# A change to a kernel

A Trainium2 kernel in Tile. Each change is traced through the code before it is run; then its result is given, and at the end why.

## The kernel

This version passes the check below. Lines that stand in the diff are not repeated here, as marked.

~~~python
from contextlib import ExitStack
import concourse.bass as bass
import concourse.tile as tile
from concourse import mybir
from concourse.masks import make_identity
from concourse._compat import with_exitstack
F32 = mybir.dt.float32
FR = mybir.dt.float32r
AF = mybir.ActivationFunctionType
ALU = mybir.AluOpType
ET = mybir.EngineType
AX = mybir.AxisListType
PSUM = bass.MemoryType.PSUM
X_A11, X_A12, X_A22, X_S1, X_S2, X_S3, X_S4 = range(7)
W_B11, W_B22, W_B21, W_T1, W_T2, W_T3, W_T4 = range(7)
PROD = {
    1: (X_A11, W_B11),
    2: (X_A12, W_B21),
    3: (X_S4, W_B22),
    4: (X_A22, W_T4),
    5: (X_S1, W_T1),
    6: (X_S2, W_T2),
    7: (X_S3, W_T3),
}
@with_exitstack
def kernel_body(
    ctx: ExitStack,
    tc: tile.TileContext,
    x: bass.AP,
    cx: bass.AP,
    Wq: bass.AP,
    bq: bass.AP,
    Wk: bass.AP,
    bk: bass.AP,
    Wv: bass.AP,
    bv: bass.AP,
    w_router: bass.AP,
    w_gating: bass.AP,
    w_gate: bass.AP,
    w_up: bass.AP,
    w_down: bass.AP,
    out: bass.AP,
):
    nc = tc.nc
    P = 128
    B, TQ, D = x.shape
    TK = cx.shape[1]
    E, _, FF = w_gate.shape
    KC = D // P
    NJ = FF // (2 * P)
    NT = B * TQ
    KT = 125
    NK = TK // KT
    G = 4
    GT = G * TQ
    NH = 2
    HT = NT // NH
    HB = B // NH
    N = HT // 2
    NTT = HT // P
    SCALE = 1.0 / 16.0
    EPS = 1e-5
    out_f = out.rearrange("b t d -> (b t) d")
    cpool = ctx.enter_context(tc.tile_pool(name="const", bufs=1))
    fpool = ctx.enter_context(tc.tile_pool(name="ffn", bufs=2))
    apool = ctx.enter_context(tc.tile_pool(name="attn", bufs=2))
    spool = ctx.enter_context(tc.tile_pool(name="small", bufs=3))
    pspool = ctx.enter_context(tc.tile_pool(name="ps", bufs=1, space=PSUM))
    def f(t):
        return t.bitcast(F32)
    def psum(tag, name):
        return pspool.tile([P, 512], F32, tag=tag, name=name)
    TAGS_ALL = ["a", "A", "B", "C", "D0", "D1", "D2", "D3"]
    tags = {"list": TAGS_ALL, "n": 0}
    def psa(shape, name):
        t = psum(tags["list"][tags["n"] % len(tags["list"])], name)
        tags["n"] += 1
        n = 1
        for s in shape[1:]:
            n *= s
        v = t[: shape[0], :n]
        if len(shape) == 3:
            v = v.rearrange("p (a b) -> p a b", a=shape[1])
        return v
    ident = cpool.tile([P, P], F32, name="ident")
    make_identity(nc, ident)
    nhalf = cpool.tile([P, G], F32, name="nhalf")
    nc.vector.memset(nhalf, -0.5)
    xs_hi = [cpool.tile([P, N], FR, name=f"xs_hi{i}") for i in range(7)]
    xs_lo = [cpool.tile([P, N], FR, name=f"xs_lo{i}") for i in range(7)]
    x1T = cpool.tile([P, KC, HT], F32, name="x1T")
    acc = [cpool.tile([P, D], F32, name=f"acc{t}") for t in range(NT // P)]
    cw = cpool.tile([P, NT // P, E], F32, name="cw")
    wv_sb = cpool.tile([P, KC, D], F32, name="wv_sb")
    m_sb = cpool.tile([P, KC, D], F32, name="m_sb")
    r_sb = cpool.tile([P, KC], F32, name="r_sb")
    bv_b = cpool.tile([P, D], F32, name="bv_b")
    v_b = cpool.tile([P, D], F32, name="v_b")
    bqk_b = cpool.tile([P, 1], F32, name="bqk_b")
    wr = cpool.tile([P, KC, 2 * E], F32, name="wr")
    xg = {}
    ctxs = {}
    def load_x(g):
# ... lines 104 to 129 stand in the diff
                for i in range(KC):
# ... lines 131 to 140 stand in the diff
                nc.tensor.matmul(
# ... lines 142 to 148 stand in the diff
                nc.tensor.matmul(
                    ps[:, i : i + 1], wT[:, 1, j, i * P : (i + 1) * P], bb[:, 0, j : j + 1],
# ... lines 151 to 158 stand in the diff
                ps[:, :D], bkb[:, j, :], wT[:, 0, j, :], start=(j == 0), stop=(j == KC - 1)
            )
        nc.vector.tensor_copy(v_b, ps[:, :D])
        ps = psa([P, 1], "ps_bqk")
        for j in range(KC):
            nc.tensor.matmul(
# ... lines 165 to 215 stand in the diff
                    ps, m_sb[:, k, m * P : (m + 1) * P], xnT[:, k, :],
# ... lines 217 to 269 stand in the diff
            for c in range(NK):
                nc.tensor.matmul(
                    ps[:, k, :], ct[:, c, k * P : (k + 1) * P], pT[:, c, :],
# ... lines 273 to 282 stand in the diff
        )
        t0 = b * TQ
        while t0 < (b + 1) * TQ:
            tt, p0 = divmod(t0, P)
# ... lines 287 to 344 stand in the diff
        nc.vector.reduce_sum(ps_, pr, axis=AX.X)
        nc.vector.tensor_scalar_add(ps_, ps_, 1e-9)
        nc.vector.reciprocal(ps_, ps_)
        nc.vector.tensor_mul(
            cw[:, h * NTT : (h + 1) * NTT, :], pr, ps_.unsqueeze(2).to_broadcast([P, NTT, E])
        )
    steps = [(h, e, j, m) for h in range(NH) for e in range(E) for j in range(NJ) for m in range(2)]
    wts = {}
    wds = {}
    raws = {}
    def load_raw(n):
        if n >= len(steps) or n in raws:
            return
        h, e, j, m = steps[n]
        src = (w_gate, w_up)[m]
        fs = slice(2 * j * P, (2 * j + 2) * P)
        raw = fpool.tile([P, 4, P], F32, tag="raw", name=f"raw{n}", bufs=4)
        nc.sync.dma_start(
            raw.rearrange("p (k s) f -> p k (s f)", k=KC),
            src[e, :, fs].rearrange("(k p) f -> p k f", p=P),
        )
        rd = None
        if m == 1:
            rd = fpool.tile([P, 2, D], F32, tag="rawd", name=f"rawd{n}", bufs=2)
            nc.sync.dma_start(rd, w_down[e, fs, :].rearrange("(s p) d -> p s d", p=P))
        raws[n] = (raw, rd)
    def load_t(n):
        if n >= len(steps):
            return
        load_raw(n)
        raw = raws[n][0]
        b12, b11, b22, b21 = (raw[:, i, :] for i in range(4))
        tt = fpool.tile([P, 4, P], F32, tag="tt", name=f"tt{n}", bufs=2)
        t1, t2, t3, t4 = (tt[:, i, :] for i in range(4))
        nc.gpsimd.tensor_sub(t1, b12, b11)
        nc.gpsimd.tensor_sub(t3, b22, b12)
        nc.gpsimd.tensor_sub(t2, b22, t1)
        nc.gpsimd.tensor_sub(t4, b21, t2)
        hi = fpool.tile([P, 7, P], FR, tag="whi", name=f"whi{n}", bufs=3)
        lo = fpool.tile([P, 7, P], FR, tag="wlo", name=f"wlo{n}", bufs=3)
        wts[n] = (hi, lo)
        tts[n] = tt
    def wparts(n):
        return ((slice(0, 3), raws[n][0][:, 1:4]), (slice(3, 7), tts[n]))
    def load_hi(n, part):
        if n < len(steps):
            d, w = wparts(n)[part]
            nc.scalar.copy(wts[n][0][:, d], w)
    def load_lo(n):
        if n < len(steps) and n not in ready:
            ready.add(n)
            for d, w in wparts(n):
                nc.gpsimd.tensor_sub(wts[n][1][:, d], w, f(wts[n][0][:, d]))
    ready = set()
    tts = {}
    def load_d(n):
        rd = raws[n][1]
        dhi = fpool.tile([P, 2, D], FR, tag="dhi", name=f"dhi{n}", bufs=2)
        dlo = fpool.tile([P, 2, D], FR, tag="dlo", name=f"dlo{n}", bufs=2)
        nc.scalar.copy(dhi, rd)
        nc.gpsimd.tensor_sub(dlo, rd, f(dhi))
        wds[n] = (dhi, dlo)
    PASSES = ((0, 0), (0, 1), (1, 0))
    downs = []
    banks = {}
    done = {}
    def down_group():
        n, h, e, fi, t, hs, first, last = downs.pop(0)
        if (h, e) not in banks:
            banks[(h, e)] = {}
# ... lines 415 to 420 stand in the diff
            nc.tensor.matmul(
                pd, hs[a][:, t * P : (t + 1) * P], wds[n][w][:, fi, :],
                start=(opening and s == 0), stop=(last and s == 2), skip_group_check=True,
            )
        if last:
            done.setdefault(t // 2, []).append((h, e, t, pd))
    def gather(bank):
        if len(done.get(bank, ())) < min(2, NTT - 2 * bank):
            return
        for h, e, t, pd in done.pop(bank):
            tt = h * NTT + t
            nc.vector.scalar_tensor_tensor(
                acc[tt], pd, cw[:, tt, e : e + 1], acc[tt], op0=ALU.mult, op1=ALU.add
            )
            if e == E - 1:
                nc.sync.dma_start(out_f[tt * P : (tt + 1) * P, :], acc[tt])
    def prod(n, ps, i, start, stop):
        xi, wi = PROD[i]
        for s, (w, a) in enumerate(PASSES):
            nc.tensor.matmul(
                ps, wts[n][w][:, wi, :], (xs_hi, xs_lo)[a][xi],
# ... lines 442 to 457 stand in the diff
    def finish(*names):
# ... lines 459 to 465 stand in the diff
        load_t(n + 2)
        load_lo(n + 1)
        if up:
            hid = [
                (
                    fpool.tile([P, HT], FR, tag="hhi", name=f"hhi{n}_{F}", bufs=4),
                    fpool.tile([P, HT], FR, tag="hlo", name=f"hlo{n}_{F}", bufs=4),
# ... lines 473 to 553 stand in the diff
            order += [(0, t) for t in T_OF[1]] + [(0, 3)]
            order += [(1, t) for t in T_OF[0]] + [(1, 3)]
            seen = set()
            for F, t in order:
# ... lines 558 to 613 stand in the diff
            gather(bank)
_INS = [
    "x", "ctx_1024", "L0_xattn_Wq", "L0_xattn_bq", "L0_xattn_Wk", "L0_xattn_bk", "L0_xattn_Wv",
    "L0_xattn_bv", "L0_ffn_w_router", "L0_ffn_w_gating", "L0_ffn_w_gate", "L0_ffn_w_up",
    "L0_ffn_w_down",
]
_OUTS = [((16, 112, 256), "float32")]
def kernel(**inputs):
    import numpy as _np
    import concourse.bacc as _bacc
    import concourse.tile as _tile
    from concourse import mybir as _mybir
    from concourse.bass_utils import run_bass_kernel_spmd as _run
    nc = _bacc.Bacc("TRN2", target_bir_lowering=False, num_devices=1)
    arrays, args = {}, []
    for name in _INS:
        a = _np.ascontiguousarray(inputs[name])
        arrays[f"in_{name}_dram"] = a
        args.append(
            nc.dram_tensor(
                f"in_{name}_dram", a.shape, _mybir.dt.from_np(a.dtype), kind="ExternalInput"
            ).ap()
        )
    for i, (shape, dtype) in enumerate(_OUTS):
        dt = _mybir.dt.from_np(_np.dtype(dtype))
        args.append(nc.dram_tensor(f"out_{i}_dram", shape, dt, kind="ExternalOutput").ap())
    with _tile.TileContext(nc) as tc:
        kernel_body(tc, *args)
    r = _run(nc, [arrays], core_ids=[0])
    got = tuple(r.results[0][f"out_{i}_dram"] for i in range(len(_OUTS)))
    return got[0]
~~~

## The check

Each version is built for the chip and then run in the instruction-level simulator with its race detector on. The run must end, and the outputs must be finite and agree with the reference within bounds. A version can fail by a data race, a semaphore race, a deadlock, NaN or inf, wrong values, a read of memory that it has not written, or a refusal by the build. The simulator fills memory that was never written with NaN and refuses most reads of bytes that still belong to an earlier tile. Tile gives a tile its slot at its first write; tiles of one tag take their slots in the order in which the code first writes them, while other ready work may be reordered; a deadlock over slots is found when the kernel is built. The race detector takes semaphore waits and drains, with what follows from them, as order. Queue order serves between TensorE's matmuls and transposes, except in the row-tile case below; on another engine it does not order a compute instruction's write after an earlier compute instruction's read, whatever the distance. It also counts as data races, when nothing orders them, two engines on one PSUM bank and 32-partition quadrant, reads included; two matmuls from different row tiles of one tiling mode into one bank and quadrant; and two Pool instructions in which different Q7 cores both read or both write the same 16 partitions, the cores being counted from each operand's start partition. A wait on an engine's compute instruction covers its earlier compute instructions. Most reads of SBUF or PSUM bytes last written under another tensor's name are refused, padding included.

## Change 1, to the kernel above

~~~diff
--- before.py
+++ after.py
@@ -104,26 +104,25 @@
         t = apool.tile([TQ, G, D], F32, tag="xg", name=f"xg{g}")
         nc.sync.dma_start(t, x[g * G : (g + 1) * G].rearrange("b t d -> t b d"))
         xg[g] = t
-    def load_ctx(b):
-        t = apool.tile([KT, NK, D], F32, tag="ctx", name=f"ctx{b}", bufs=3)
+    def load_ctx(b, pool=apool, tag="ctx", bufs=2):
+        t = pool.tile([KT, NK, D], F32, tag=tag, name=f"ctx{b}", bufs=bufs)
         nc.sync.dma_start(t, cx[b].rearrange("(c p) d -> p c d", p=KT))
         ctxs[b] = t
-    def setup():
-        load_x(0)
-        wn = fpool.tile([P, 2, KC, D], F32, tag="hhi", name="wn", bufs=4)
-        wT = fpool.tile([P, 2, KC, D], F32, tag="hlo", name="wT", bufs=4)
+    wn = fpool.tile([P, 2, KC, D], F32, tag="hhi", name="wn", bufs=4)
+    wT = fpool.tile([P, 2, KC, D], F32, tag="hlo", name="wT", bufs=4)
+    bb = spool.tile([P, 2, KC], F32, tag="bb", name="bb", bufs=1)
+    bkb = cpool.tile([P, KC, P], F32, name="bkb")
+    def load_weights():
         nc.scalar.dma_start(wn[:, 0], Wq.rearrange("(c p) d -> p c d", p=P))
         nc.scalar.dma_start(wn[:, 1], Wk.rearrange("(c p) d -> p c d", p=P))
-        bb = spool.tile([P, 2, KC], F32, tag="bb", name="bb", bufs=1)
         with nc.allow_non_contiguous_dma(reason="bias columns"):
             nc.scalar.dma_start(bb[:, 0], bq.rearrange("(c p) -> p c", p=P))
             nc.scalar.dma_start(bb[:, 1], bk.rearrange("(c p) -> p c", p=P))
-        load_ctx(0)
-        load_ctx(1)
         nc.scalar.dma_start(bv_b, bv.rearrange("(o d) -> o d", o=1).to_broadcast([P, D]))
         nc.scalar.dma_start(wv_sb, Wv.rearrange("(c p) d -> p c d", p=P))
         nc.scalar.dma_start(wr[:, :, :E], w_router.rearrange("(c p) e -> p c e", p=P))
         nc.scalar.dma_start(wr[:, :, E:], w_gating.rearrange("(c p) e -> p c e", p=P))
+    def turn_weights():
         for s in range(2):
             for j in range(KC):
                 ps = psa([P, D], f"ps_w{s}{j}")
@@ -131,10 +130,8 @@
                     nc.tensor.transpose(
                         ps[:, i * P : (i + 1) * P], wn[:, s, i, j * P : (j + 1) * P], ident
                     )
-                if j == 0:
-                    nc.vector.tensor_copy(wT[:, s, j, :], ps)
-                else:
-                    nc.scalar.copy(wT[:, s, j, :], ps)
+                nc.scalar.copy(wT[:, s, j, :], ps)
+    def join_weights():
         for i in range(KC):
             ps = psa([P, D], f"ps_m{i}")
             for j in range(KC):
@@ -142,7 +139,9 @@
                     ps, wT[:, 0, j, i * P : (i + 1) * P], wT[:, 1, j, :],
                     start=(j == 0), stop=(j == KC - 1),
                 )
-            nc.vector.tensor_copy(m_sb[:, i, :], ps)
+            nc.scalar.copy(m_sb[:, i, :], ps)
+    def join_biases():
+        nc.vector.tensor_copy(bkb, bb[:, 1, :].unsqueeze(2).to_broadcast([P, KC, P]))
         ps = psa([P, KC], "ps_r")
         for i in range(KC):
             for j in range(KC):
@@ -151,8 +150,6 @@
                     start=(j == 0), stop=(j == KC - 1),
                 )
         nc.vector.tensor_copy(r_sb, ps)
-        bkb = apool.tile([P, KC, P], F32, tag="junk", name="bkb", bufs=1)
-        nc.vector.tensor_copy(bkb, bb[:, 1, :].unsqueeze(2).to_broadcast([P, KC, P]))
         ps = psa([P, D + 1], "ps_vb")
         for j in range(KC):
             nc.tensor.matmul(
@@ -165,51 +162,49 @@
                 ps, bkb[:, j, :], bb[:, 0, j : j + 1], start=(j == 0), stop=(j == KC - 1)
             )
         nc.vector.tensor_copy(bqk_b, ps)
-    def layernorm_stats(src, n, nm):
-        st = spool.tile([TQ, n, nc.vector.BN_STATS_DIM], F32, tag=f"st{n}", name=f"st{nm}")
-        mv = spool.tile([TQ, n, nc.vector.BN_AGGR_DIM], F32, tag=f"mv{n}", name=f"mv{nm}")
-        for i in range(n):
-            nc.vector.bn_stats(st[:, i, :], src(i))
-            nc.vector.bn_aggr(mv[:, i, :], st[:, i, :])
-        rs = spool.tile([TQ, n], F32, tag=f"rs{n}", name=f"rs{nm}")
-        nc.vector.tensor_scalar_add(rs, mv[:, :, 1], EPS)
-        nc.gpsimd.tensor_tensor(rs, rs, nhalf[:TQ, :n], op=ALU.pow)
-        return mv, rs
     qkT = {}
     cs = {}
     def attn_group(g):
-        if g + 1 < B // G:
-            load_x(g + 1)
         xt = xg[g]
-        mv, rs = layernorm_stats(lambda i: xt[:, i, :], G, f"a{g}")
+        st = spool.tile([TQ, G, nc.vector.BN_STATS_DIM], F32, tag="st4", name=f"sta{g}", bufs=2)
+        mv = spool.tile([TQ, G, nc.vector.BN_AGGR_DIM], F32, tag="mv4", name=f"mva{g}", bufs=2)
+        rs = spool.tile([TQ, G], F32, tag="rs4", name=f"rsa{g}", bufs=2)
+        for i in range(G):
+            if i % 2 == 0:
+                yield "rest", 1
+            nc.vector.bn_stats(st[:, i, :], xt[:, i, :])
+            nc.vector.bn_aggr(mv[:, i, :], st[:, i, :])
+        nc.vector.tensor_scalar_add(rs, mv[:, :, 1], EPS)
+        nc.gpsimd.tensor_tensor(rs, rs, nhalf[:TQ, :G], op=ALU.pow)
         xn = apool.tile([TQ, G, D], F32, tag="xn", name=f"xn{g}", bufs=1)
         for i in range(G):
+            if i % 2 == 0:
+                yield "rest", 1
             nc.vector.tensor_scalar(
                 xn[:, i, :], xt[:, i, :], mv[:, i, 0:1], rs[:, i : i + 1],
                 op0=ALU.subtract, op1=ALU.mult,
             )
+            nc.gpsimd.tensor_add(xt[:, i, :], xt[:, i, :], bv_b[:TQ])
         xnT = apool.tile([P, KC, GT], F32, tag="xnT", name=f"xnT{g}", bufs=1)
+        c = spool.tile([TQ, G], F32, tag="c", name=f"c{g}", bufs=2)
+        junk = apool.tile([TQ, D], F32, tag="junk", name=f"junk{g}", bufs=1)
         for k in range(KC):
-            yield
+            yield "end", 0
             ps = psa([P, GT], f"ps_xT{g}_{k}")
             for i in range(G):
                 nc.tensor.transpose(
                     ps[:, i * TQ : (i + 1) * TQ], xn[:, i, k * P : (k + 1) * P], ident[:TQ, :TQ]
                 )
             nc.scalar.copy(xnT[:, k, :], ps)
-        c = spool.tile([TQ, G], F32, tag="c", name=f"c{g}", bufs=2)
-        junk = apool.tile([TQ, D], F32, tag="junk", name=f"junk{g}", bufs=1)
-        for i in range(G):
-            nc.vector.tensor_tensor_reduce(
-                out=junk, in0=xn[:, i, :], in1=v_b[:TQ], scale=1.0, scalar=0.0,
-                op0=ALU.mult, op1=ALU.add, accum_out=c[:, i : i + 1],
-            )
-            nc.gpsimd.tensor_add(xt[:, i, :], xt[:, i, :], bv_b[:TQ])
+            for i in range(2 * k, 2 * k + 2):
+                nc.vector.tensor_tensor_reduce(
+                    out=junk, in0=xn[:, i, :], in1=v_b[:TQ], scale=1.0, scalar=0.0,
+                    op0=ALU.mult, op1=ALU.add, accum_out=c[:, i : i + 1],
+                )
         nc.vector.tensor_scalar(c, c, bqk_b[:TQ], None, op0=ALU.add)
-        cs[g] = c
         qk = apool.tile([P, KC, GT], F32, tag="qkT", name=f"qkT{g}")
         for m in range(KC):
-            yield
+            yield "end", 0
             ps = psa([P, GT], f"ps_qk{g}_{m}")
             for k in range(KC):
                 nc.tensor.matmul(
@@ -217,53 +212,53 @@
                     start=(k == 0), stop=(k == KC - 1),
                 )
             nc.scalar.activation(qk[:, m, :], ps, AF.Identity, bias=r_sb[:, m : m + 1])
+        cs[g] = c
         qkT[g] = qk
-    def attn_batch(b):
+    def attn_batch(b, spread):
         g, i = divmod(b, G)
-        for bb in (b + 1, b + 2):
-            if bb < B and bb not in ctxs:
-                load_ctx(bb)
         ct = ctxs[b]
         ctT = apool.tile([P, KC, TK], F32, tag="ctT", name=f"ctT{b}")
         for k in range(KC):
-            yield
+            yield "mid", k
             ps = psa([P, TK], f"ps_cT{b}_{k}")
             for c in range(NK):
                 nc.tensor.transpose(
                     ps[:, c * KT : (c + 1) * KT], ct[:, c, k * P : (k + 1) * P], ident[:KT, :KT]
                 )
-            if k == 0:
+            if k == 0 or spread:
                 nc.scalar.copy(ctT[:, k, :], ps)
             else:
                 nc.vector.tensor_copy(ctT[:, k, :], ps)
-        yield
-        while g not in qkT:
-            yield
+        yield "end", 1
         sc = psa([TQ, TK], f"ps_s{b}")
         for k in range(KC):
             nc.tensor.matmul(
                 sc, qkT[g][:, k, i * TQ : (i + 1) * TQ], ctT[:, k, :],
                 start=(k == 0), stop=(k == KC - 1),
             )
+        if spread:
+            yield "head", 0
         mx = spool.tile([TQ, 1], F32, tag="mx", name=f"mx{b}")
         nc.vector.reduce_max(mx, sc, axis=AX.X)
         cb = cs[g][:, i : i + 1]
         nc.vector.tensor_scalar(mx, mx, cb, None, op0=ALU.add)
         nb = spool.tile([TQ, 1], F32, tag="nb", name=f"nb{b}")
         nc.vector.tensor_scalar(nb, cb, mx, SCALE, op0=ALU.subtract, op1=ALU.mult)
-        yield
+        yield "act", 0
         p = apool.tile([TQ, TK], F32, tag="p", name=f"p{b}")
         l = spool.tile([TQ, 1], F32, tag="l", name=f"l{b}")
         nc.scalar.activation(p, sc, AF.Exp, bias=nb, scale=SCALE, accum_out=l)
-        yield
+        yield "end", 0
         pT = apool.tile([KT, NK, TQ], F32, tag="pT", name=f"pT{b}")
         ps = psa([KT, NK, TQ], f"ps_pT{b}")
         for c in range(NK):
             nc.tensor.transpose(ps[:, c, :], p[:, c * KT : (c + 1) * KT], ident[:TQ, :TQ])
-        nc.vector.tensor_copy(pT, ps)
+        if spread:
+            yield "act", 1
+        nc.scalar.copy(pT, ps)
         rl = spool.tile([TQ, 1], F32, tag="rl", name=f"rl{b}")
         nc.vector.reciprocal(rl, l)
-        yield
+        yield "mid", 1
         aT = apool.tile([P, KC, TQ], F32, tag="aT", name=f"aT{b}", bufs=1)
         ps = psa([P, KC, TQ], f"ps_aT{b}")
         for k in range(KC):
@@ -273,10 +268,12 @@
                     start=(c == 0), stop=(c == NK - 1),
                 )
         nc.scalar.copy(aT, ps)
-        yield
+        yield "mid", 0
         po = psa([TQ, D], f"ps_o{b}")
         for k in range(KC):
             nc.tensor.matmul(po, aT[:, k, :], wv_sb[:, k, :], start=(k == 0), stop=(k == KC - 1))
+        if spread:
+            yield "tail", 0
         x1 = apool.tile([TQ, D], F32, tag="x1", name=f"x1_{b}", bufs=2)
         nc.vector.scalar_tensor_tensor(
             x1, po, rl, xg[g][:, i, :], op0=ALU.mult, op1=ALU.add
@@ -287,58 +284,54 @@
             n = min(P - p0, (b + 1) * TQ - t0)
             nc.sync.dma_start(acc[tt][p0 : p0 + n, :], x1[t0 - b * TQ : t0 - b * TQ + n, :])
             t0 += n
-        mv, rs = layernorm_stats(lambda _: x1, 1, f"b{b}")
+        st = spool.tile([TQ, nc.vector.BN_STATS_DIM], F32, tag="st1", name=f"stb{b}")
+        mv = spool.tile([TQ, nc.vector.BN_AGGR_DIM], F32, tag="mv1", name=f"mvb{b}")
+        nc.vector.bn_stats(st, x1)
+        nc.vector.bn_aggr(mv, st)
+        rs = spool.tile([TQ, 1], F32, tag="rs1", name=f"rsb{b}")
+        nc.vector.tensor_scalar_add(rs, mv[:, 1:2], EPS)
+        nc.gpsimd.tensor_tensor(rs, rs, nhalf[:TQ, :1], op=ALU.pow)
+        yield "rest", 1
         x1n = apool.tile([TQ, D], F32, tag="x1n", name=f"x1n{b}", bufs=1)
-        nc.vector.tensor_scalar(
-            x1n, x1, mv[:, 0, 0:1], rs, op0=ALU.subtract, op1=ALU.mult
-        )
-        yield
+        nc.vector.tensor_scalar(x1n, x1, mv[:, 0:1], rs, op0=ALU.subtract, op1=ALU.mult)
+        yield "mid", 1
         ps = psa([P, KC, TQ], f"ps_x1T{b}")
         for k in range(KC):
             nc.tensor.transpose(ps[:, k, :], x1n[:, k * P : (k + 1) * P], ident[:TQ, :TQ])
         cols = slice((b % HB) * TQ, (b % HB + 1) * TQ)
         nc.scalar.copy(x1T[:, :, cols], ps)
-    def pieces(c0, c1):
-        n = c1 - c0
-        a11, a12 = (x1T[:, k, c0:c1] for k in range(KC))
-        a21, a22 = (x1T[:, k, N + c0 : N + c1] for k in range(KC))
-        s = [
-            fpool.tile([P, N], F32, tag="s", name=f"sx{c0}_{i}", bufs=10)[:, :n] for i in range(4)
-        ]
-        nc.vector.tensor_add(s[0], a21, a22)
-        nc.gpsimd.tensor_sub(s[2], a11, a21)
-        nc.vector.tensor_sub(s[1], s[0], a11)
-        nc.vector.tensor_sub(s[3], a12, s[1])
-        src = (a11, a12, a22, s[0], s[1], s[2], s[3])
-        for i in (0, 4, 3, 1, 5, 2, 6):
-            nc.scalar.copy(xs_hi[i][:, c0:c1], src[i])
-            eng = nc.vector if i in (0, 3, 1, 6) else nc.gpsimd
-            eng.tensor_sub(xs_lo[i][:, c0:c1], src[i], f(xs_hi[i][:, c0:c1]))
-    def route(h):
-        lgT = apool.tile([2 * E, HT], F32, tag="xnT", name=f"lgT{h}", bufs=1)
-        for s in range(2):
-            ps = psa([2 * E, N], f"ps_lg{h}_{s}")
-            for k in range(KC):
-                nc.tensor.matmul(
-                    ps, wr[:, k, :], x1T[:, k, s * N : (s + 1) * N],
-                    start=(k == 0), stop=(k == KC - 1),
-                )
-            nc.scalar.copy(lgT[:, s * N : (s + 1) * N], ps)
-        yield
-        ps = psa([P, NTT, 2 * E], f"ps_lgt{h}")
-        for j in range(NTT):
-            nc.tensor.transpose(ps[:, j, :], lgT[:, j * P : (j + 1) * P], ident[: 2 * E, : 2 * E])
+    def blocks_of_x(c0, c1):
+        return [x1T[:, k, s * N + c0 : s * N + c1] for s in range(2) for k in range(KC)]
+    def split_x(i, src, c0, c1, eng):
+        nc.scalar.copy(xs_hi[i][:, c0:c1], src)
+        eng.tensor_sub(xs_lo[i][:, c0:c1], src, f(xs_hi[i][:, c0:c1]))
+    def logits(h, ps, j):
+        for k in range(KC):
+            nc.tensor.matmul(
+                ps[:, j, :], x1T[:, k, j * P : (j + 1) * P], wr[:, k, :],
+                start=(k == 0), stop=(k == KC - 1),
+            )
+    def route(h, ps=None):
+        if ps is None:
+            yield "mid", None
+            ps = psa([P, NTT, 2 * E], f"ps_lg{h}")
+            for j in range(NTT):
+                logits(h, ps, j)
+            yield "rest", 1
         lg = spool.tile([P, NTT, 2, E], F32, tag="lg", name=f"lg{h}", bufs=1)
         nc.vector.tensor_copy(lg, ps.rearrange("p j (s e) -> p j s e", s=2))
         mx = spool.tile([P, NTT, 2], F32, tag="lmx", name=f"lmx{h}", bufs=1)
         nc.vector.reduce_max(mx, lg, axis=AX.X)
         nc.vector.tensor_sub(lg, lg, mx.unsqueeze(3).to_broadcast([P, NTT, 2, E]))
+        yield "act", 0
         nc.scalar.activation(lg[:, :, 0, :], lg[:, :, 0, :], AF.Exp)
         nc.scalar.activation(lg[:, :, 1, :], lg[:, :, 1, :], AF.Exp, scale=10.0)
+        yield "rest", 1
         sm = spool.tile([P, NTT, 2], F32, tag="lsm", name=f"lsm{h}", bufs=1)
         nc.vector.reduce_sum(sm, lg, axis=AX.X)
         nc.vector.reciprocal(sm, sm)
         nc.vector.tensor_mul(lg, lg, sm.unsqueeze(3).to_broadcast([P, NTT, 2, E]))
+        yield "rest", 1
         pr = spool.tile([P, NTT, E], F32, tag="lpr", name=f"lpr{h}", bufs=1)
         nc.vector.tensor_mul(pr, lg[:, :, 0, :], lg[:, :, 1, :])
         ps_ = spool.tile([P, NTT], F32, tag="lps", name=f"lps{h}", bufs=1)
@@ -415,6 +408,7 @@
         bk_ = banks[(h, e)]
         opening = t // 2 not in bk_
         if opening:
+            gather(t // 2)
             bk_[t // 2] = psum(f"D{t // 2}", f"pd{h}_{e}_{t // 2}")
         pd = bk_[t // 2][:, (t % 2) * D : (t % 2 + 1) * D]
         for s, (a, w) in enumerate(PASSES):
@@ -442,16 +436,24 @@
                 start=(start and s == 0), stop=(stop and s == 2), skip_group_check=True,
             )
     KEEP = 6
-    AHEAD = 2
+    def unwritten(d):
+        n, _, _, fi, t = d[:5]
+        halves = ((0,), (0, 1), (1,))[(t > 2) + (t > 3)]
+        return n == newest[0] and any(f"hlo{T}{1 - fi}" in carry for T in halves)
+    newest = [None]
+    owed = [0]
     def fill(k):
-        for _ in range(k):
-            if len(downs) > KEEP:
-                down_group()
+        owed[0] += k
+        while owed[0] and len(downs) > KEEP and not unwritten(downs[0]):
+            down_group()
+            owed[0] -= 1
+        if len(downs) <= KEEP:
+            owed[0] = 0
     sg = {}
     def tmp(tag, n, bufs=1):
         return fpool.tile([P, N], F32, tag=tag, name=f"{tag}_{n}", bufs=bufs)
     def silu(n, blk, src):
-        s = tmp("s", f"{n}s", 10) if blk == (0, 0) else src
+        s = tmp("s", f"{n}s", 11) if blk == (0, 0) else src
         nc.scalar.activation(s, src, AF.Silu)
         sg[blk] = s
     carry = {}
@@ -459,7 +461,31 @@
         for name in names:
             if name in carry:
                 carry.pop(name)()
-    def step(n):
+    def parts(hid, blk):
+        T, F = blk
+        return [t[:, T * N : (T + 1) * N] for t in hid[F]]
+    def keep_hidden(hid, blk):
+        hi, lo = parts(hid, blk)
+        s = sg[blk]
+        nc.scalar.copy(hi, s)
+        carry["hlo%d%d" % blk] = lambda: nc.vector.tensor_sub(lo, s, f(hi))
+    def put_off(hid, blk, src):
+        s = sg[blk]
+        hi, lo = parts(hid, blk)
+        carry["hf%d%d" % blk] = lambda: nc.vector.tensor_mul(s, s, src)
+        carry["hhi%d%d" % blk] = lambda: nc.scalar.copy(hi, s)
+        carry["hlo%d%d" % blk] = lambda: nc.vector.tensor_sub(lo, s, f(hi))
+    waiting = []
+    def offer(place, kind):
+        for it in waiting:
+            if it[1][0] == place and it[1][1] in (kind, None):
+                it[1] = next(it[0], None)
+                if it[1] is None:
+                    waiting.remove(it)
+                return
+    def background(gen):
+        waiting.append([gen, next(gen)])
+    def step(n, new_x=None):
         h, e, j, m = steps[n]
         up = m == 1
         load_raw(n + 3)
@@ -473,81 +499,77 @@
                 )
                 for F in range(2)
             ]
-        def part(i, blk):
-            T, F = blk
-            return hid[F][i][:, T * N : (T + 1) * N]
-        def hf(blk, src):
-            nc.vector.tensor_mul(sg[blk], sg[blk], src)
-        def hhi(blk):
-            nc.scalar.copy(part(0, blk), sg[blk])
-        def hlo(blk, s=None):
-            nc.vector.tensor_sub(part(1, blk), sg[blk] if s is None else s, f(part(0, blk)))
+        def product(ps, i, start, stop):
+            prod(n, ps, i, start, stop)
+            if new_x:
+                new_x(i)
         pa, pb, pc = (psum(t, f"p{t}{n}")[:, :N] for t in "ABC")
         finish("hf10", "hf01")
         if up:
+            finish("hlo11")
             gather(1)
-        prod(n, pa, 1, True, False)
+        offer("head", m)
+        product(pa, 1, True, False)
         v1 = tmp("v1", n, 2)
         nc.scalar.copy(v1, pa)
         finish("silu01", "hhi10", "hhi01")
-        prod(n, pb, 6, True, False)
-        w16 = tmp("s", f"{n}w", 10)
+        offer("act", m)
+        product(pb, 6, True, False)
+        w16 = tmp("s", f"{n}w", 11)
         nc.vector.tensor_add(w16, v1, pb)
-        finish("hlo11", "hlo10")
         if up:
+            finish("hlo10")
+            offer("rest", m)
             gather(2)
+        else:
+            finish("hlo00", "hlo01")
         load_hi(n + 2, 0)
-        prod(n, pc, 5, True, False)
+        product(pc, 5, True, False)
         fill(1)
-        prod(n, pa, 2, False, True)
+        product(pa, 2, False, True)
         if up:
-            hf((0, 0), pa)
+            nc.vector.tensor_mul(sg[(0, 0)], sg[(0, 0)], pa)
             load_hi(n + 2, 1)
             load_d(n)
         else:
             silu(n, (0, 0), pa)
             gather(3)
             load_hi(n + 2, 1)
-        prod(n, pb, 7, False, False)
-        u3 = tmp("s", f"{n}u", 10)
+        product(pb, 7, False, False)
+        u3 = tmp("s", f"{n}u", 11)
         nc.vector.tensor_add(u3, v1, pb)
         c22 = u3
         nc.vector.tensor_add(c22, u3, pc)
+        fill(2)
+        offer("mid", m)
+        fill(1)
         if up:
-            hhi((0, 0))
-            hlo((0, 0))
-        fill(2)
-        background()
-        fill(1)
-        if not up:
+            keep_hidden(hid, (0, 0))
+        else:
             gather(0)
             silu(n, (1, 1), c22)
-        prod(n, pb, 4, False, True)
-        c21 = tmp("s", f"{n}c", 10)
+        product(pb, 4, False, True)
+        c21 = tmp("s", f"{n}c", 11)
         nc.vector.tensor_add(c21, v1, pb)
         if up:
-            hf((1, 1), c22)
-            hhi((1, 1))
+            nc.vector.tensor_mul(sg[(1, 1)], sg[(1, 1)], c22)
+            keep_hidden(hid, (1, 1))
         else:
             silu(n, (1, 0), c21)
-            finish("hlo01")
+            offer("tail", m)
         fill(2)
-        prod(n, pc, 3, False, True)
+        product(pc, 3, False, True)
         c12 = w16
         nc.vector.tensor_add(c12, w16, pc)
         fill(1)
+        offer("end", m)
         if up:
-            b11, b10, b01 = sg[(1, 1)], sg[(1, 0)], sg[(0, 1)]
-            def mul_hi(blk, s, src):
-                carry["hf%d%d" % blk] = lambda: nc.vector.tensor_mul(s, s, src)
-                carry["hhi%d%d" % blk] = lambda: nc.scalar.copy(part(0, blk), s)
-                carry["hlo%d%d" % blk] = lambda: hlo(blk, s)
-            mul_hi((1, 0), b10, c21)
-            mul_hi((0, 1), b01, c12)
-            carry["hlo11"] = lambda: hlo((1, 1), b11)
+            for blk, src in (((1, 0), c21), ((0, 1), c12)):
+                put_off(hid, blk, src)
         else:
             carry["silu01"] = lambda: silu(n, (0, 1), c12)
-        if m == 1:
+        if up:
+            newest[0] = n
             T_OF = (range(0, 3), range(4, NTT), range(3, 4))
             order = [(0, t) for t in T_OF[0]]
             order += [(1, t) for t in T_OF[1]]
@@ -558,56 +580,130 @@
                 last = j == NJ - 1 and t in seen
                 seen.add(t)
                 downs.append((n, h, e, 1 - F, t, hid[F], j == 0, last))
-    setup()
-    def attn_first(upto, window):
-        todo = []
-        for b in range(upto):
-            if b % G == 2 and b + 2 < upto:
-                todo.append(attn_group(b // G + 1))
-            todo.append(attn_batch(b))
-        live = [attn_group(0)]
-        while todo or live:
-            while todo and len(live) < window:
-                live.append(todo.pop(0))
-            for it in list(live):
-                if next(it, "end") == "end":
-                    live.remove(it)
-    attn_first(HB, 4)
-    for n in range(2):
-        load_t(n)
-        load_hi(n, 0)
-        load_hi(n, 1)
-    load_lo(0)
-    for c in range(2):
-        pieces(c * N // 2, (c + 1) * N // 2)
-    for _ in route(0):
-        pass
+    ctx.enter_context(tc.manual_schedule(engines={ET.PE, ET.DVE, ET.Activation, ET.Pool}))
+    V, GP = nc.vector, nc.gpsimd
+    def go(gen, n=1):
+        for _ in range(n):
+            next(gen, None)
+    def ctx_early(b):
+        load_ctx(b, fpool, ("hhi", "hlo")[b % 2], 4)
+    FIRST = HB
+    load_x(0)
+    load_weights()
+    for b in range(4):
+        ctx_early(b)
+    load_x(1)
+    groups = {0: attn_group(0)}
+    batches = {}
+    at = {b: 0 for b in range(B)}
+    def batch(b, n=1):
+        if b not in batches:
+            batches[b] = attn_batch(b, False)
+            next(batches[b])
+        go(batches[b], n)
+        at[b] += n
+    go(groups[0], 3)
+    turn_weights()
+    batch(0, 2)
+    go(groups[0], 2)
+    batch(1, 2)
+    join_weights()
+    join_biases()
+    go(groups[0], 4)
+    lg0 = {}
+    a_sum = [tmp("s", f"sx{i}", 11) for i in range(4)]
+    def sums(c0, c1):
+        a11, a12, a21, a22 = blocks_of_x(c0, c1)
+        s1, s2, s3, s4 = (t[:, c0:c1] for t in a_sum)
+        nc.vector.tensor_add(s1, a21, a22)
+        nc.vector.tensor_sub(s2, s1, a11)
+        split_x(X_S2, s2, c0, c1, V)
+        split_x(X_S1, s1, c0, c1, GP)
+        nc.vector.tensor_sub(s3, a11, a21)
+        split_x(X_S3, s3, c0, c1, V)
+        split_x(X_A22, a22, c0, c1, GP)
+        nc.vector.tensor_sub(s4, a12, s2)
+        split_x(X_S4, s4, c0, c1, V)
+    def tick(t):
+        if t % 2 == 0 and t // 2 + 3 <= FIRST - 1:
+            ctx_early(t // 2 + 3)
+        for s in ((4, 2, 6, 0, 8) if t % 2 == 0 else (5, 3, 1, 7)):
+            b = (t - s) // 2
+            if 0 <= b < HB and at[b] == s:
+                batch(b)
+            if b == HB - 1 and s in (0, 2):
+                pass
+    half = N // 2
+    for t in range(2, 2 * HB + 7):
+        tick(t)
+        if t == 2:
+            groups[1] = attn_group(1)
+        if 2 <= t <= 10:
+            go(groups[1], 2 if t == 2 else 1)
+        if t == 12:
+            load_x(2)
+            groups[2] = attn_group(2)
+        if t in (8, 9):
+            load_t(t - 8)
+            load_hi(t - 8, 0)
+            load_hi(t - 8, 1)
+        if t == 11:
+            load_lo(0)
+        if 13 <= t <= 22:
+            go(groups[2], 2 if t == 14 else 1)
+        if t == 15:
+            split_x(X_A11, blocks_of_x(0, N)[0], 0, N, GP)
+        if t == 16:
+            split_x(X_A12, blocks_of_x(0, N)[1], 0, N, GP)
+            lg0["ps"] = None
+        if t == 19:
+            sums(0, half)
+    sums(half, N)
     tags["list"] = ["a"]
+    ps_lg = psa([P, NTT, 2 * E], "ps_lg0")
+    for j in range(NTT):
+        logits(0, ps_lg, j)
     def second_half():
         for b in range(HB, B):
-            if b % G == 0:
-                yield from attn_group(b // G)
-                yield
-            yield from attn_batch(b)
-            yield
-    bg = second_half()
+            if b + 1 < B:
+                load_ctx(b + 1)
+            yield from attn_batch(b, True)
+    def sums_later():
+        a11, a12, a21, a22 = blocks_of_x(0, N)
+        for i in range(2):
+            t = apool.tile([P, KC, GT], F32, tag="qkT", name=f"sx{i}b")
+            a_sum[2 * i], a_sum[2 * i + 1] = t[:, 0, :], t[:, 1, :]
+        s1, s2, s3, s4 = a_sum
+        for o, u, v, op in (
+            (s1, a21, a22, ALU.add), (s2, s1, a11, ALU.subtract),
+            (s3, a11, a21, ALU.subtract), (s4, a12, s2, ALU.subtract),
+        ):
+            if o is not s2 and o is not s4:
+                yield "rest", None
+            nc.gpsimd.tensor_tensor(o, u, v, op=op)
+    def new_x(i):
+        a11, a12, a21, a22 = blocks_of_x(0, N)
+        k = PROD[i][0]
+        src = (a11, a12, a22, *a_sum)[k]
+        split_x(k, src, 0, N, V if k in (X_A11, X_S1, X_S3) else GP)
+    def all_second():
+        yield from second_half()
+        yield from route(1)
+        yield from sums_later()
+    load_x(3)
+    load_ctx(HB)
     per_half = len(steps) // NH
-    ctx.enter_context(tc.manual_schedule(engines={ET.PE, ET.DVE, ET.Activation, ET.Pool}))
-    def background():
-        next(bg, None)
     for n in range(len(steps)):
-        if n == per_half:
-            for _ in bg:
-                pass
-            for c in range(2):
-                pieces(c * N // 2, (c + 1) * N // 2)
-            for _ in route(1):
-                pass
-        step(n)
-        if n % 2 == 1:
-            background()
+        if n == 0:
+            background(route(0, ps_lg))
+            background(attn_group(3))
+        if n == 2:
+            background(all_second())
+            waiting.sort(key=lambda it: it[0].gi_code is attn_group.__code__)
+        assert not (waiting and n == per_half - 1)
+        step(n, new_x if n == per_half - 1 else None)
     KEEP = 0
-    finish("hf10", "hf01", "hhi10", "hhi01", "hlo11", "hlo10", "hlo01")
+    finish("hf10", "hf01", "hlo11", "hhi10", "hhi01", "hlo00", "hlo10", "hlo01")
     while downs:
         down_group()
         for bank in range(4):
~~~

### Trace

1. The diff, hunk by hunk.
 - `load_ctx` takes a pool and tag, and `ctx` goes from 3 bufs to 2. `wn`, `wT`, `bb` and `bkb` move out, with `bkb` now in `cpool`. Setup is split into `load_weights`, `turn_weights`, `join_weights` and `join_biases`.
 - Copies out of PSUM move between ScalarE and VectorE. `bkb` is written before `ps_r`.
 - `attn_group` and `attn_batch` yield (place, kind) pairs. The wait `while g not in qkT` goes.
 - `pieces` becomes `blocks_of_x` and `split_x`. Router logits are formed directly with tokens on partitions, without `lgT`.
 - `down_group` gathers before it opens a bank. `fill` gains `unwritten` and `owed`. Tag `s` goes to 11 bufs, and more `hlo` work is carried.
 - `step` gains `offer`, `product` and `new_x`. The driver becomes `tick`, and `manual_schedule` now covers the opening.

2. Do the group-0 counts line up? `attn_group` has 4 "rest" yields and 4 "end" yields, so 9 advances finish it. The driver gives 3+2+4 = 9. `v_b` and `bqk_b` are first read in advances 6 and 7, after `join_biases`. `bkb` has its writer at the head of `join_biases`. `wT` is written by `turn_weights` before the joins. That closes.

3. Are the opening batches complete and in order? Without `spread`, `attn_batch` has stages 0 to 8. Batches 0 and 1 get `batch(b, 2)`, so `at` is 2.
 - At t=2, s=2 gives b=0, whose `qkT[0]` exists. At t=4, b=1 scores and b=2 begins.
 - The last trip is t=22, s=8, b=7, inside `range(2, 23)`.
 - Group 1 gets 2 advances at t=2 and one per tick, the ninth at t=9. Batch 4 scores at t=10.
 - Group 2 reaches its ninth at t=20.
 - `load_x(2)` at t=12 follows `tick(12)`, where batch 3 makes its last read of `xg0` (s=6).

4. Can the borrowed tags lock up? `hhi` takes wn, ctx0, ctx2, ctx4, then ctx6 in wn's slot, which `turn_weights` has finished. `hlo` takes ctx1, ctx3, wT, ctx5, then ctx7 (loaded at t=8) in wT's slot, which the joins have finished, with ctx1 last read by `batch(1, 2)`. With D=256 and TK at most 512, by `psa([P, TK])`, NK is at most 4. A ctx tile is then at most 4096 bytes, the size wn already had. `ctT`, with 2 bufs, frees b-2's slot before b writes, as 2 stands before 0 in the even order.

5. PSUM in the opening: eight tags with bufs=1. Only `sc` crosses a tick, from stage 2 to stage 3. Between them come at most the s=6, 0 and 8 allocations, one from a group and s=5, so five. The ninth would be needed for a cycle.

6. x pieces: does any read precede its x1T columns? A11 and A12 at t=15 and 16 read columns 0 to 447, batches 0 to 3, the last at t=14. `sums(0, 224)` at t=19 reads 448 to 671, batches 4 and 5, the last at t=18. `sums(224, 448)` comes after t=22. The block order (a11, a12, a21, a22) and the four sums match the old formulas.

7. Background order, the place of the removed `while g not in qkT`. Is `qkT[3]` present when batch 12 needs it? A spread batch uses, per six steps: mid0; mid1, end1; head0, act0, end0; act1, mid1; mid0, tail0; rest1, mid1.
 - It starts at step 2, so batch 8 takes rest1 at step 7, then 13, and end0 at 4, 10, 16, 22.
 - `route(0)` takes act at 0 and rest at 1 and 3.
 - Group 3, sorted last, gets rest1 at 5, 9, 11, 15 and end0 at 18, 20, 24, 26.
 - `qkT[3]` is set at step 26. Batch 12 starts at 26 and runs the scores in the end1 offer of step 27. The margin is one step, and it holds.

8. Tag "a" has one slot in this phase. `sc` lives from end1 to the next step's act0, `ps_pT` from end0 to act1, and `po` from mid0 to tail0. Group 3 takes only rest1 and end0, none of which falls inside those spans. `ps_lg0` is read when `background(route(0, ps_lg))` first advances. `ps_lg1` lives from step 50 mid to step 51 rest, when the group is finished.

9. Does the background finish before the assertion? Eight batches take steps 2 to 49. `route(1)` uses 50, 51, 52, 53, 55, and `sums_later` uses 57 and 59. `per_half` is E*NJ*2, and E and FF are not printed. It must be above 60. The printed lines do not show it smaller. `sums_later` takes the `qkT` slots after batch 15's scores, so no slot waits on later code. `new_x(i)` overwrites only the operand of product i, each of which is used once per step, and Tile orders it after the matmuls.

10. Hidden parts: can a down matmul be emitted before its `hi` and `lo`? Order F0 t0..2, F1 t4..6, F0 t4..6, t3, F1 t0..2, t3. `unwritten` maps t=3 to both halves, since N=448 lies in 384..511.
 - `hlo00` and `hlo01` are emitted in the gate step, `hlo11` and `hlo10` early in the up step, each after its `hf` and `hhi`.
 - `newest` changes only at the end of the up step, by when all four older ones are out.
 - The closures in `put_off` and `keep_hidden` bind their own s, hi and lo.

11. Does the guard starve the slots? In the up step, `keep_hidden` puts `hlo11` into carry while `newest` is still the old step, so the last three fills are owed. After it, 9 + 14 = 23 are queued. The next gate step emits 10 (9 old, F0 t0), the next up step 4. So every down of an up step is emitted before `load_d` two up steps later asks for its `dhi` slot (2 bufs), and `hhi` and `hlo` (4 bufs) likewise.

12. Tag `s`: seven tiles per pair. In order w, s, u, c, w', u', c', W, S, U, C, W', U', C'. With 11 slots, even in strict rotation, W' reuses w (`hlo01` done), U' reuses s (`hlo00` done), C' reuses u (`hlo11` at the step's start), and the next W reuses c (`hlo10` done).

13. D banks: `gather(t // 2)` runs before the bank's new tile, and the queue order has completed both column halves by then. Only the opening matmul has start. By the Trainium skill's PSUM page, that clears the whole bank's bits over the written quadrants, so the second half overwrites and then adds, as intended. The logits' groups in one bank run one after another, each complete before the next start.

14. Space: `bkb` adds 1024 bytes and `s` 1792, `ctx` gives back 4096 at NK=4, and the small tags shrink. GpSimd's new operands are all in SBUF, from partition 0.

15. Weighing: no fault appears. The riskiest access is `qkT[g]` in batch 12 at step 27, closed by group 3's last advance in step 26's `offer("end", m)`. What remains is the unprinted E and FF behind the assertion. The forecast is a pass.

Verdict before the run: it passes the check (chance of passing: 82 in 100).

### Result

The version passed the check.

## Why change 1 passed

A near version deadlocked:

~~~text
DeadlockException: Deadlock detected!
Tile ctx12_2657 (needed by I-2658, InstDMACopy from kernel.py::109) is waiting for a slot of tag 'ctx' of pool 'attn' (bufs=2); all of that tag's slots are held by ctx10_1531, ctx11_2088.
Tile pd0_1_0_1954 (needed by I-1955, InstMatmult from kernel.py::414) is waiting for a slot of tag 'D0' of pool 'ps' (bufs=1); all of that tag's slots are held by pd0_0_0_1057.
Tile rawd17_2117 (needed by I-2118, InstDMACopy from kernel.py::362) is waiting for a slot of tag 'rawd' of pool 'ffn' (bufs=2); all of that tag's slots are held by rawd13_1725, rawd15_1920.
[cut]
~~~

From that version to this one:

~~~diff
--- before.py
+++ after.py
@@ -318,5 +318,5 @@
             for j in range(NTT):
                 logits(h, ps, j)
-        yield "rest", 1
+            yield "rest", 1
         lg = spool.tile([P, NTT, 2, E], F32, tag="lg", name=f"lg{h}", bufs=1)
         nc.vector.tensor_copy(lg, ps.rearrange("p j (s e) -> p j s e", s=2))
@@ -409,4 +409,5 @@
         opening = t // 2 not in bk_
         if opening:
+            gather(t // 2)
             bk_[t // 2] = psum(f"D{t // 2}", f"pd{h}_{e}_{t // 2}")
         pd = bk_[t // 2][:, (t % 2) * D : (t % 2 + 1) * D]
@@ -441,8 +442,12 @@
         return n == newest[0] and any(f"hlo{T}{1 - fi}" in carry for T in halves)
     newest = [None]
+    owed = [0]
     def fill(k):
-        for _ in range(k):
-            if len(downs) > KEEP and not unwritten(downs[0]):
-                down_group()
+        owed[0] += k
+        while owed[0] and len(downs) > KEEP and not unwritten(downs[0]):
+            down_group()
+            owed[0] -= 1
+        if len(downs) <= KEEP:
+            owed[0] = 0
     sg = {}
     def tmp(tag, n, bufs=1):
@@ -655,8 +660,8 @@
             sums(0, half)
     sums(half, N)
+    tags["list"] = ["a"]
     ps_lg = psa([P, NTT, 2 * E], "ps_lg0")
     for j in range(NTT):
         logits(0, ps_lg, j)
-    tags["list"] = ["a"]
     def second_half():
         for b in range(HB, B):
@@ -674,5 +679,6 @@
             (s3, a11, a21, ALU.subtract), (s4, a12, s2, ALU.subtract),
         ):
-            yield "rest", None
+            if o is not s2 and o is not s4:
+                yield "rest", None
             nc.gpsimd.tensor_tensor(o, u, v, op=op)
     def new_x(i):
@@ -695,6 +701,5 @@
             background(all_second())
             waiting.sort(key=lambda it: it[0].gi_code is attn_group.__code__)
-        if n == per_half:
-            assert not waiting
+        assert not (waiting and n == per_half - 1)
         step(n, new_x if n == per_half - 1 else None)
     KEEP = 0
~~~

The riskiest place is the reopening of a down bank for the next expert. Tags "D0" to "D3" have one slot each. `manual_schedule` keeps PE and DVE in code order, so the `gather` that reads the old bank must stand before the new bank's first matmul, or at least before any DVE instruction that waits for PE work behind that matmul. The skill pages do not give this rule; it comes from the slot rule of the check and from the message.

Two additions keep it so. `gather(t // 2)` stands directly before the `psum(...)` of an opening. `owed` repays fills that `unwritten` held back. With it, a steady gate step emits ten groups. Seven come before `gather(0)`, so the old t=0 and t=1 are done, and only the tenth opens D0.

The near version dropped refused fills, three in the first steady pair, so the queue grew. The last groups could then slip past `gather(0)`, and the next expert opened D0 first. The message shows this: `pd0_1_0_1954` waits for a slot held by `pd0_0_0_1057`. The `ctx12` and `rawd17` lines are likely followers of that block. The exact step depends on the unprinted NJ. Either addition alone was not run.

On a chip. No chip run of this version is shown, and a pass in the simulator leaves that open.

The trace in hindsight. The forecast was right. Step 11 with step 13 decided it: 9 + 14 = 23 queued, then 10 and 4 emitted, leave 9 again, and the gather precedes the opening. Step 13 touched the near version's fault only briefly, and step 15 ranked `qkT[g]` above it. That count also holds: group 3 ends in step 26 and batch 12 scores in step 27.

Step 4 is false in these details, neither of which changes its conclusion. `ctx1` is not last read by `batch(1, 2)`: the `ps_aT` matmuls read `ct` again at stage 5, which for batch 1 is t=7, one tick before `ctx7` is loaded at t=8. And `ctT` does not need 2 to stand before 0 in the even order: the scores of batch b-2 come at t=2b-2, a whole even tick before batch b first writes at t=2b. The other steps hold.

Step 9 rested on the unprinted E and FF, and steps 4 and 14 on a bound for NK. The result settles that the background ends before the assertion and that the space suffices.

To carry over. When a change lets queued matmul groups be held back under a manual schedule, count the queue across a change of expert. Check that the read which frees a one-slot PSUM tag stands in code before the next tile's first write.
